# A change to a kernel

A Trainium2 kernel in raw Bass for eight cores. Each change is traced through the code before it is run; then its result is given, and at the end why.

## The inputs

From the reference program:

~~~python
kernel_name = 'mk_seq_preln_d1_jaxref_2048_43f538'
~~~

The reference program's inputs, by name, type and shape, before any split over the cores:

~~~text
L0_attn_x: float32 [4, 2048, 2048]
L0_attn_w_dq: float32 [2048, 768]
L0_attn_g_q: float32 [768]
L0_attn_w_uq: float32 [768, 3072]
L0_attn_w_dkv: float32 [2048, 512]
L0_attn_w_kr: float32 [2048, 64]
L0_attn_g_kv: float32 [512]
L0_attn_w_uk: float32 [512, 2048]
L0_attn_w_uv: float32 [512, 2048]
L0_attn_w_o: float32 [2048, 2048]
L0_ffn_wq_gate: int32 [5632, 2048]
L0_ffn_s_gate: float32 [5632]
L0_ffn_wq_up: int32 [5632, 2048]
L0_ffn_s_up: float32 [5632]
L0_ffn_wq_down: int32 [2048, 5632]
L0_ffn_s_down: float32 [2048]
~~~

## The kernel

This version passes the check below. Parts that the changes do not touch are left out, as marked.

~~~python
import math
import numpy as np
import ml_dtypes
import concourse.bass as bass
import concourse.mybir as mybir
from concourse.bass_utils import run_bass_kernel_spmd
F32 = mybir.dt.float32
BF16 = mybir.dt.bfloat16
I32 = mybir.dt.int32
AF = mybir.ActivationFunctionType
ALU = mybir.AluOpType
AX = mybir.AxisListType
S = 2048
DM = 2048
H = 16
NOPE = 128
RD = 64
VD = 128
QL = 768
KVL = 512
HID = 5632
NQ = 1024
NT = 16
SCALE = float(1.0 / math.sqrt(192.0))
LN_EPS = 1e-5
RMS_EPS = 1e-6
MAGIC = 8388608.0
NH = HID // 128
TOP = 229344
BASE = TOP - 200 * 1024
STG = 4
RING = 12
AHEAD = 8
SLOTS = 11
PIECES = 4 * NH
UNITS = 24
NU = H * UNITS
KRING = 3
LOOK = 2
LAG = 3
PRING = 6
ORDER = ((0, 0), (0, 1), (0, 2), (0, 3), (0, 4), (1, 0), (0, 5), (1, 1), (0, 6), (1, 2), (0, 7), (1, 3),
         (1, 8), (1, 9), (1, 10), (1, 11), (1, 4), (1, 12), (1, 5), (1, 13), (1, 6), (1, 14), (1, 7), (1, 15))
FIRST = (0, 5)
LAST = (10, 23)
KEY_STEPS = (2, 7, 12, 17)
NORM_STEPS = (20, 21, 22, 23)
BOUND_STEP = 8
TURN_STEPS = (16, 30)
ROOT_BITS = float(0x1FBD1DF5)
C_HI = 6.28125
C_MID = float(np.float32(2 * np.pi - C_HI))
C_LO = float(np.float64(2 * np.pi) - np.float64(C_HI) - np.float64(np.float32(C_MID)))
INV2PI = float(1.0 / (2 * np.pi))
LOG1E4_32 = float(np.log(10000.0) / 32.0)
class Count:
    def __init__(self, nc, name, table):
        self.guard = nc.semaphore(name)
        self.h = self.guard.__enter__()
        self.name, self.table, self.n = name, table, 0
    def up(self, *key, by=1):
        self.n += by
        self.table[(self.name,) + key] = self.n
        return self.h, by
    def dma(self, *key):
        return self.up(*key, by=16)
    def also(self, *key):
        self.table[(self.name,) + key] = self.n
    def at(self, *key):
        return self.h, self.table.get((self.name,) + key, 1)
    def now(self):
        return self.h, self.n
class Alloc:
    def __init__(self, nc):
        self.nc = nc
        self.guards = {}
        self.order = {}
        self.k = 0
    def put(self, name, g):
        t = g.__enter__()
        self.guards[name] = g
        self.order[name] = self.k
        self.k += 1
        return t
    def sb(self, name, shape, dt, side=None):
        return self.put(name, self.nc.sbuf_tensor("%s__%d" % (name, self.k), shape, dt, side=side))
    def ps(self, name, shape, dt=F32):
        return self.put(name, self.nc.psum_tensor("%s__%d" % (name, self.k), shape, dt))
    def free(self, *names):
        for name in sorted(names, key=lambda n: -self.order[n]):
            self.guards.pop(name).__exit__(None, None, None)
            self.order.pop(name)
class Mem:
    pass
def dram(nc):
    d = Mem()
    def inp(name, shape, dt=F32):
        return nc.dram_tensor(name, shape, dt, kind="ExternalInput").ap()
    d.x_own = inp("x_own", [NQ, DM])
    d.x_oth = inp("x_oth", [NQ, DM])
    d.pos = inp("pos", [128, NT])
    d.second = inp("second", [128, 1])
    d.w_kvr = inp("w_kvr", [128, 16, KVL + RD])
    d.w_cq = inp("w_cq", [128, 16, QL])
    d.g_q_b = inp("g_q_b", [128, QL])
    d.g_kv_b = inp("g_kv_b", [128, KVL])
    d.w_uq_pe = inp("w_uq_pe", [128, 6, 1024])
    d.w_uq_no = inp("w_uq_no", [2, 128, 6, 1024])
    d.w_uk = inp("w_uk", [4, 128, 4, 512])
    d.w_uv = inp("w_uv", [128, 4, H * VD])
    d.w_o = inp("w_o", [H * VD, DM])
    d.wg = inp("wg", [NH, 128, DM], I32)
    d.s_gate_t = inp("s_gate_t", [128, NH])
    d.wu = inp("wu", [NH, 128, DM], I32)
    d.s_up_t = inp("s_up_t", [128, NH])
    d.wd = inp("wd", [4, 11, 128, 2048], I32)
    d.s_down_b = inp("s_down_b", [128, DM])
    d.y_out = nc.dram_tensor("y", [NQ, DM], F32, kind="ExternalOutput").ap()
    d.x1_scr = nc.dram_tensor("x1_scr", [NQ, DM], F32, kind="Internal").ap()
    return d
def memory(nc):
    al, m = Alloc(nc), Mem()
    m.al = al
    sb, ps = al.sb, al.ps
    def at(name, shape, dt, kb):
        return nc.alloc_sbuf_tensor_at(name, shape, dt, offset=BASE + int(kb * 1024))
    m.iden = sb("iden", [128, 128], BF16)
    m.pick = sb("pick", [128, 255], BF16)
    m.mask = sb("mask", [128, 128], BF16)
    m.ones16 = sb("ones16", [64, 16], BF16)
    m.rec = [sb("rec%d" % i, [128, 2, 2], F32) for i in range(2)]
    m.epsln = sb("epsln", [128, 1], F32)
    m.epsrms = sb("epsrms", [128, 1], F32)
    m.sgate_c = sb("sgate_c", [128, NH], F32)
    m.sup_c = sb("sup_c", [128, NH], F32)
    m.pos = sb("pos", [128, NT], F32)
    m.second = sb("second", [128, 1], F32)
    m.invf = sb("invf", [128, 32], F32)
    m.invfr = sb("invfr", [128, 32], F32)
    m.st = [sb("st%d" % i, [128, 32], F32) for i in range(3)]
    m.st2 = [sb("st2%d" % i, [128, 32], F32) for i in range(2)]
    m.rs = [sb("rs%d" % i, [128, 8], F32) for i in range(2)]
    m.warm = sb("warm", [128, 1], F32)
    m.qs = sb("qs", [128, 8, 16], BF16)
    m.qsf = sb("qsf", [128, 2, 16], F32)
    m.kmx = sb("kmx", [128, 32], F32)
    m.ra = sb("ra", [128, 4, 32], F32)
    m.kvn = [at("kvn%d" % i, [128, KVL + RD], BF16, -2.75 + 1.125 * i) for i in range(2)]
    m.x = [at("x%d" % i, [128, DM], F32, 8 * i if i < 4 else 140 + 8 * (i - 4)) for i in range(6)]
    m.ta, m.tk, m.t1, m.t2 = [at("trig%d" % i, [128, NT, 32], F32, 32 + 2 * i) for i in range(4)]
    m.cqn = [at("cqn%d" % i, [128, QL], BF16, 156 + 1.5 * i) for i in range(2)]
    m.gq = at("gq", [128, QL], F32, 159)
    m.idif = at("idif", [128, 128], F32, 46)
    m.mdif = at("mdif", [128, 64], F32, 46.5)
    m.v = at("v", [128, H, 16, VD + 1], BF16, -0.5)
    m.wo_sb = at("wo_sb", [128, 16, DM], BF16, 0)
    m.kvT = at("kvT", [128, 4, S], BF16, 64)
    m.kpe = at("kpe", [65, S], BF16, 80)
    m.cqT = at("cqT", [128, 6, NQ], BF16, 84)
    m.cos = at("cos", [128, NT, 32], F32, 96)
    m.sin = at("sin", [128, NT, 32], F32, 98)
    m.wcq = at("wcq", [128, 16, QL], BF16, 100)
    m.wq = [at("wq%d" % i, [128, 6, 1024], BF16, 100 + 12 * i) for i in range(3)]
    m.wuv = at("wuv", [128, 4, H * VD], BF16, 124)
    m.h = [at("h%d" % i, [128, DM], BF16, 164 + 4 * i) for i in range(2)]
    m.hT = [at("hT%d" % i, [128, 16, 128], BF16, 172 + 4 * i) for i in range(2)]
    m.gkv = at("gkv", [128, KVL], F32, 198)
    m.wkvr = at("wkvr", [128, 16, KVL + RD], BF16, 180)
    m.qa = at("qa", [128, 32, 32], F32, 152)
    m.qb = at("qb", [128, 32, 32], F32, 156)
    m.qr = [at("qr%d" % i, [128, H, 2, 32], BF16, 160 + 2 * i) for i in range(2)]
    m.qrs = [at("qrs%d" % i, [128, H, RD], BF16, 164 + 2 * i) for i in range(2)]
    m.qsq = [at("qsq%d" % i, [128, 512], BF16, 96 + 2 * i) for i in range(2)]
    m.q = at("q", [128, H, NQ], BF16, 136)
    m.qpe = at("qpe", [65, H, NQ], BF16, 168)
    m.kno = [at("kno%d" % i, [128, S], BF16, 108 + 4 * i if i < 2 else 88) for i in range(KRING)]
    m.pen = at("pen", [128, 512], F32, 116)
    m.sums = at("sums", [128, 512], F32, 118)
    m.bnd = at("bnd", [16, NQ], BF16, -2.5)
# ... lines 180 to 186 left out
    m.x1t = [at("x1t%d" % i, [128, DM], F32, 64 + 8 * i) for i in range(2)]
    m.h2 = [at("h2%d" % i, [128, DM], BF16, 192 + 4 * i) for i in range(2)]
    m.xc = [at("xc%d" % i, [128, 8, 512], BF16, 80 + 8 * i) for i in range(7)]
    m.stg = [at("stg%d" % i, [128, 1024], I32, 168 + 4 * i) for i in range(STG)]
    m.b12 = at("b12", [128, 1024], BF16, 184)
# ... lines 192 to 222 left out
    al.free("ps_cx0", "ps_f", "ps_s2", "ps_s1", "ps_s0", "ps_cx1")
    m.ps_t2 = ps("ps_t2", [128, 16, 128], BF16)
    m.ps_o = [ps("ps_o%d" % i, [128, 512]) for i in range(6)]
    al.free("ps_t2", *["ps_o%d" % i for i in range(6)])
    m.ps_m = [None] * 8
    for i in (6, 7, 0, 1, 2, 3, 4, 5):
# ... lines 229 to 237 left out
        def c(name):
            self.every.append(Count(nc, name, table))
            return self.every[-1]
# ... lines 241 to 256 left out
    def leave(self):
        for c in reversed(self.every):
            c.guard.__exit__(None, None, None)
def x_slot(n):
    return n % 4 if n < 8 else 4 + n % 2
def kv_bank(m, n):
    return m.ps_v[0] if n < 8 and n % 2 else m.ps_kv
def turned_count(s, n):
    return s.act if n < 8 else s.dve
def head_of(u):
    return u // UNITS
def slot_of(u):
    return ORDER[u % UNITS][0]
def block_of(u):
    return ORDER[u % UNITS][1]
def first_of(u):
    return u % UNITS in FIRST
def last_of(u):
    return u % UNITS in LAST
def pass_of(u):
    return 2 * head_of(u) + slot_of(u)
def last_unit(p):
    return p // 2 * UNITS + LAST[p % 2]
def is_masked(u):
    return slot_of(u) == 0 or block_of(u) >= 8
def start_of(u):
    return 64 * (block_of(u) % 8) if is_masked(u) else 0
def ready(s, u):
    return s.pool.at("masked", u) if is_masked(u) else s.act.at("exp", u)
def key_step(i):
    return KEY_STEPS.index(i % UNITS) if head_of(i) < H - LOOK and i % UNITS in KEY_STEPS else None
def norm_step(i):
    return NORM_STEPS.index(i % UNITS) if head_of(i) < H - LOOK and i % UNITS in NORM_STEPS else None
def turn_step(i):
    if i % UNITS == TURN_STEPS[0]:
        return 2 * head_of(i)
    if i >= UNITS and i % UNITS == TURN_STEPS[1] - UNITS:
        return 2 * head_of(i) - 1
    return None
PEN, KEYS, NORMS = range(3)
TASKS = []
# ... lines 298 to 302 left out
TASK_HEAD = H - len(TASKS) // 2
def task_event(j):
    kind, h, n = TASKS[j]
    return {PEN: ("pe sums", n), KEYS: ("k", h, n), NORMS: ("k sums", h)}[kind]
def sync_program(e, d, m, s):
    def rows(n):
        src = d.x_oth if n < 8 else d.x_own
        e.dma_start(out=m.x[x_slot(n)][:, :], in_=src[(n % 8) * 128:(n % 8 + 1) * 128, :]).then_inc(*s.x_in[x_slot(n)].dma(n))
# ... lines 311 to 328 left out
def gpsimd_program(e, d, m, s):
# ... lines 330 to 350 left out
    for t in range(8):
        b = t % 2
        e.wait_ge(*s.dve.at("q products", t))
        if t >= 2:
            e.wait_ge(*s.pe.at("q turned", t - 2))
            e.wait_ge(*s.act.at("q pe squares", t - 2))
        e.tensor_tensor(m.qr[b][:, :, 0, :], qa[:, :, 0, :], qb[:, :, 1, :], ALU.subtract).then_inc(*pool.up("q lower", t))
        e.tensor_tensor(m.qr[b][:, :, 1, :], qa[:, :, 1, :], qb[:, :, 0, :], ALU.add).then_inc(*pool.up("q rotated", t))
    def key_weights(g):
        e.dma_start(out=m.wuk[g % 2][:, :, :], in_=d.w_uk[g, :, :, :]).then_inc(*s.wuk_in[g % 2].dma(g))
# ... lines 361 to 371 left out
    def out_rows(c):
        e.dma_start(out=m.wo_sb[:, c, :], in_=d.w_o[c * 128:(c + 1) * 128, :]).then_inc(*s.wo_in[c].dma("o"))
# ... lines 374 to 392 left out
def tensor_program(t, d, m, s):
    pe = s.pe
    def turn(n):
        t.wait_ge(*s.act.at("h", n))
        if n == 0:
            t.wait_ge(*s.dve.at("identity"))
        else:
            t.wait_ge(*s.dve.at("hT", n - 1))
            t.wait_ge(*s.act.at("hT", n - 1))
        for c in range(16):
            i = t.transpose(m.ps_h[:, c, :], m.h[n % 2][:, c * 128:(c + 1) * 128], m.iden[:, :])
            if c in (7, 15):
                i.then_inc(*pe.up("turned", n, c // 8))
    def project_kv(n):
        t.wait_ge(*s.dve.at("hT", n))
        t.wait_ge(*s.act.at("hT", n))
        if n >= 2:
            t.wait_ge(*s.dve.at("kv", n - 2 if n < 9 else n - 1))
        for c in range(16):
            if n == 0 and c % 4 == 0:
                t.wait_ge(*s.wkvr_in[c // 4].at("kvr"))
            i = t.matmul(kv_bank(m, n)[:, :], m.hT[n % 2][:, c, :], m.wkvr[:, c, 0:KVL], start=(c == 0), stop=(c == 15))
        i.then_inc(*pe.up("kv", n))
    def project_rest(n):
# ... lines 417 to 419 left out
        if n >= 8:
            if n > 8:
                t.wait_ge(*s.dve.at("cq", n - 1))
            for c in range(16):
                if n == 8 and c % 4 == 0:
                    t.wait_ge(*s.wcq_in[c // 4].at("cq"))
                t.matmul(m.ps_cq[:, 0:512], hT[:, c, :], m.wcq[:, c, 0:512], start=(c == 0), stop=(c == 15))
# ... lines 427 to 430 left out
    def turn_kv(n):
        t.wait_ge(*s.dve.at("kv", n))
        t.wait_ge(*s.dve.at("k rotated", n))
        if n > 8:
            t.wait_ge(*s.dve.at("cqT", n - 1))
        elif n:
            t.wait_ge(*s.act.at("kvT", n - 1))
        for c in range(4):
            t.transpose(m.ps_t[:, c, :], m.kvn[n % 2][:, c * 128:(c + 1) * 128], m.iden[:, :])
        t.transpose(m.ps_t[0:64, 4, :], m.kvn[n % 2][:, KVL:KVL + RD], m.iden[:, :]).then_inc(*pe.up("kv turned", n))
    def turn_cq(n):
        t.wait_ge(*s.dve.at("cq", n))
        t.wait_ge(*s.dve.at("kvT", n))
        for c in range(6):
            i = t.transpose(m.ps_t[:, c, :], m.cqn[n % 2][:, c * 128:(c + 1) * 128], m.iden[:, :])
        i.then_inc(*pe.up("cq turned", n))
    def values(pair, part):
        t.wait_ge(*s.dve.at("kvT", 8 + pair))
# ... lines 449 to 484 left out
    def rotated_part(n):
# ... lines 486 to 492 left out
        for c in range(6):
            for half in range(2):
                i = t.matmul(qp[:, half * 512:(half + 1) * 512], m.cqT[:, c, n * 128:(n + 1) * 128],
                             m.wq[0][:, c, half * 512:(half + 1) * 512], start=(c == 0), stop=(c == 5))
        i.then_inc(*pe.up("q pe", n))
    def turn_queries(n):
        t.wait_ge(*s.pool.at("q rotated", n))
        if n:
            t.wait_ge(*s.act.at("q pe", n - 1))
        rows = m.qr[n % 2][:, :, :, :].rearrange("p h two f -> p h (two f)")
        for h in range(H):
            i = t.transpose(m.ps_qt[:, h, :], rows[:, h, :], m.iden[:, :])
        i.then_inc(*pe.up("q turned", n))
    def query_half(h, n):
            if h % 8 == 0 and n == 0:
                t.wait_ge(*s.wq_in[1 + h // 8].at("no", h // 8))
            j = 2 * h + n
# ... lines 510 to 525 left out
    def query_norms(h):
        if h == 8:
            t.wait_ge(*s.act.at("q length", 0))
        for n in range(2):
            t.wait_ge(*s.act.at("q squares", h, n))
            t.matmul(m.ps_nq[:, n * 512:(n + 1) * 512], m.pick[:, 127 - h:255 - h], m.qsq[n][:, :],
                     start=(h % 8 == 0), stop=(h % 8 == 7)).then_inc(*pe.up("q norms", h, n))
    def rotated_norms(g):
        t.wait_ge(*s.dve.at("q pe sums", 7))
        for n in range(8):
            t.matmul(m.ps_nq[0:16, n * 128:(n + 1) * 128], m.qs[:, n, :], m.iden[:, :], start=False, stop=False)
    def project_keys(h, n, out):
        g = h // 4
        if h % 4 == 0 and n == 0:
            t.wait_ge(*s.wuk_in[g % 2].at(g))
        for c in range(4):
            i = t.matmul(out, m.wuk[g % 2][:, c, (h % 4) * 128:(h % 4 + 1) * 128], m.kvT[:, c, n * 512:(n + 1) * 512],
                         start=(c == 0), stop=(c == 3))
        i.then_inc(*pe.up("k", h, n))
    def key_norms(h, n, out, squares):
        t.wait_ge(*s.dve.at("k squares", h, n))
        r = 127 - 32 * n - h
        t.matmul(out, m.pick[:, r:r + 128], squares, start=(n == 0), stop=(n == 3)).then_inc(*pe.up("k norms", h, n))
# ... lines 549 to 583 left out
    for i in range(NU + LAG):
# ... lines 585 to 622 left out
        for j in range(a0 // 128, 4):
            i_mm = t.matmul(m.ps_cx[b][:, j // 2, j % 2 * (VD + 1):(j % 2 + 1) * (VD + 1)], m.p[:, u % PRING, j * 128:(j + 1) * 128],
                            m.v[:, h, kc, :], start=first_of(u) and j % 2 == 0, stop=last_of(u) and j == 3,
                            skip_group_check=True)
        i_mm.then_inc(*pe.up("values", u))
    tensor_second(t, d, m, s)
def turn_context(t, m, s, p):
    t.wait_ge(*s.dve.at("ctx rows", p))
    for j in range(4):
        c = 256 * (j // 2 * 4 + 3) + j % 2 * 128
        i = t.transpose(m.ps_cx[p % 2][:, :, :].rearrange("p b c -> p (b c)").bitcast(BF16)[:, c:c + 128],
                        m.cxn[p % 2][:, j * 128:(j + 1) * 128], m.iden[:, :])
    i.then_inc(*s.pe.up("ctx turned", p))
def vector_program(v, d, m, s):
    dve = s.dve
    def after():
        v.wait_ge(*dve.now())
# ... lines 640 to 679 left out
    def turned_left(n):
        v.wait_ge(*s.pe.at("turned", n, 0))
        if n >= 2:
            v.wait_ge(*s.pe.at("projected", n - 2))
        v.tensor_copy(m.hT[n % 2][:, 0:8, :], m.ps_h[:, 0:8, :]).then_inc(*dve.up("hT", n))
    def kv_rows(n):
        rs = m.rs[n % 2]
        v.wait_ge(*s.act.at("kv dev", n))
        v.reciprocal(rs[:, 4:5], rs[:, 2:3]).then_inc(*dve.up("kv rdev", n))
        after()
        if n >= 2:
            v.wait_ge(*s.pe.at("kv turned", n - 2))
        v.scalar_tensor_tensor(m.kvn[n % 2][:, 0:KVL], kv_bank(m, n)[:, :], rs[:, 4:5], m.gkv[:, :],
                               ALU.mult, ALU.mult).then_inc(*dve.up("kv", n))
    def rotate_key(n):
        v.wait_ge(*(s.act.at("cq dev", n) if n >= 8 else s.pe.at("projected", n)))
        kr = m.ps_cq[:, QL:QL + RD].rearrange("p (two f) -> p two f", two=2)
        v.tensor_tensor(m.ra[:, 0:2, :], kr, m.cos[:, n, :].unsqueeze(1).to_broadcast([128, 2, 32]), ALU.mult).then_inc(*dve.up("k cos", n))
        v.tensor_tensor(m.ra[:, 2:4, :], kr, m.sin[:, n, :].unsqueeze(1).to_broadcast([128, 2, 32]), ALU.mult).then_inc(*dve.up("k sin", n))
        after()
        v.tensor_sub(m.kvn[n % 2][:, KVL:KVL + 32], m.ra[:, 0, :], m.ra[:, 3, :]).then_inc(*dve.up("k lower", n))
        v.tensor_add(m.kvn[n % 2][:, KVL + 32:KVL + 64], m.ra[:, 1, :], m.ra[:, 2, :]).then_inc(*dve.up("k rotated", n))
    def cq_rows(n):
        rs = m.rs[n % 2]
        v.reciprocal(rs[:, 5:6], rs[:, 3:4]).then_inc(*dve.up("cq rdev", n))
        after()
        if n >= 10:
            v.wait_ge(*s.pe.at("cq turned", n - 2))
        v.scalar_tensor_tensor(m.cqn[n % 2][:, :], m.ps_cq[:, 0:QL], rs[:, 5:6], m.gq[:, :],
                               ALU.mult, ALU.mult).then_inc(*dve.up("cq", n))
    def cq_columns(n):
        v.wait_ge(*s.pe.at("cq turned", n))
        v.tensor_copy(m.cqT[:, :, (n - 8) * 128:(n - 7) * 128], m.ps_t[:, 0:6, :]).then_inc(*dve.up("cqT", n))
    def value_rows(n):
        kc, hg = n // 4, n % 4
        v.wait_ge(*s.pe.at("v", n))
        v.tensor_copy(m.v[:, hg * 4:(hg + 1) * 4, kc, 0:VD], m.ps_v[0][:, :].rearrange("p (h f) -> p h f", h=4)).then_inc(*dve.up("v", n))
# ... lines 717 to 720 left out
    v.wait_ge(*s.act.at("trig"))
    v.tensor_mul(m.tk[:, :, :], m.tk[:, :, :], m.t2[:, :, :]).then_inc(*dve.up("half sine"))
    after()
    v.tensor_scalar(m.tk[:, :, :], m.tk[:, :, :], 2.0, None, ALU.mult).then_inc(*dve.up("sine 2"))
    v.tensor_scalar(m.t2[:, :, :], m.t1[:, :, :], -2.0, 1.0, ALU.mult, ALU.add).then_inc(*dve.up("cosine 2"))
    after()
    v.tensor_mul(m.t1[:, :, :], m.tk[:, :, :], m.t2[:, :, :]).then_inc(*dve.up("half sine 4"))
    after()
    v.tensor_mul(m.t2[:, :, :], m.tk[:, :, :], m.tk[:, :, :]).then_inc(*dve.up("sine 2 squared"))
# ... lines 730 to 769 left out
    def query_sums(n):
        v.wait_ge(*s.act.at("q pe squares", n))
        v.reduce_sum(m.qsf[:, n % 2, :], m.qrs[n % 2][:, :, :], AX.X).then_inc(*dve.up("q pe sums of", n))
        after()
        v.tensor_copy(m.qs[:, n, :], m.qsf[:, n % 2, :]).then_inc(*dve.up("q pe sums", n))
    def query_rows(h):
        v.wait_ge(*s.pe.at("q", 2 * h))
        v.tensor_copy(m.q[:, h, 0:512], m.ps_q[0 if h < 8 else (2 * h) % 4][:, :]).then_inc(*dve.up("q", 2 * h))
# ... lines 778 to 789 left out
    def key_rows(h, n, ps):
        v.wait_ge(*s.pe.at("k", h, n))
        v.tensor_copy(m.kno[h % KRING][:, n * 512:(n + 1) * 512], ps).then_inc(*dve.up("k", h, n))
    def key_squares(h, n, out):
        after()
        v.tensor_tensor(out, m.kno[h % KRING][:, n * 512:(n + 1) * 512], m.kno[h % KRING][:, n * 512:(n + 1) * 512],
                        ALU.mult).then_inc(*dve.up("k squares", h, n))
    def key_sums(h, ps):
        v.wait_ge(*s.pe.at("k norms", h, 3))
        v.wait_ge(*dve.at("pe sums", 3))
        v.tensor_tensor(m.sums[:, :], ps, m.pen[:, :], ALU.add).then_inc(*dve.up("k sums", h))
    def key_max(h):
        after()
        v.reduce_max(m.kmx[:, 0:1], m.sums[:, :], AX.X).then_inc(*dve.up("k max", h, 0))
        after()
        for n in range(1, 4):
            v.tensor_copy(m.kmx[0:16, n:n + 1], m.kmx[32 * n:32 * n + 16, 0:1]).then_inc(*dve.up("k max", h, n))
# ... lines 807 to 845 left out
    def normalise(p):
        v.wait_ge(*s.pe.at("values", last_unit(p)))
        cx = m.ps_cx[p % 2][:, :, 0:2 * (VD + 1)].rearrange("p b (t c) -> p b t c", c=VD + 1)
        v.reciprocal(m.rec[p % 2][:, :, :], cx[:, :, :, VD]).then_inc(*dve.up("one over sum", p))
        after()
        if p >= 2:
            v.wait_ge(*s.pe.at("ctx turned", p - 2))
        v.tensor_tensor(m.cxn[p % 2][:, :].rearrange("p (b t c) -> p b t c", b=2, t=2), cx[:, :, :, 0:VD],
                        m.rec[p % 2][:, :, :].unsqueeze(3).to_broadcast([128, 2, 2, VD]), ALU.mult).then_inc(*dve.up("ctx rows", p))
    def context_columns(p):
        h, sl = p // 2, p % 2
        v.wait_ge(*s.pe.at("ctx turned", p))
        v.tensor_copy(m.q[:, h, sl * 512:(sl + 1) * 512].rearrange("p (b c) -> p b c", b=2),
                      m.ps_cx[sl][:, :, :].rearrange("p b c -> p (b c)").bitcast(BF16).rearrange("p (b c) -> p b c", b=2)[:, :, 768:1024]
                      ).then_inc(*dve.up("ctx", p))
    for i in range(NU + LAG):
# ... lines 862 to 866 left out
        if n is not None:
            key_rows(hk, n, m.ps_f[:, :])
        if i >= LAG and last_of(i - LAG):
            normalise(pass_of(i - LAG))
        if n is not None:
            key_squares(hk, n, m.ksq[n][:, :])
        n = norm_step(i)
        if n == 3:
            key_sums(hk, m.ps_f[:, :])
        if i % UNITS == BOUND_STEP and LOOK < hk <= H:
            key_max(hk - 1)
            bound(hk - 1)
    context_columns(2 * H - 1)
    vector_second(v, d, m, s)
def kv_columns(copy, e, m, s, count, n):
    off, c0 = (64, n * 256) if n < 8 else (0, (n - 8) * 256)
    e.wait_ge(*s.pe.at("kv turned", n))
    copy(m.kvT[:, :, c0:c0 + 256].rearrange("p c (b k) -> p c b k", b=2)[:, :, :, off:off + 64],
         m.ps_t[:, 0:4, :].rearrange("p c (b k) -> p c b k", b=2)).then_inc(*count.up("kvT rows", n))
    copy(m.kpe[0:64, c0:c0 + 256].rearrange("p (b k) -> p b k", b=2)[:, :, off:off + 64],
         m.ps_t[0:64, 4, :].rearrange("p (b k) -> p b k", b=2)).then_inc(*count.up("kvT", n))
def scalar_program(a, d, m, s):
    act = s.act
    def after():
        a.wait_ge(*act.now())
# ... lines 892 to 895 left out
    def deviation(n):
        st = m.st[n % 3]
        a.wait_ge(*s.dve.at("var", n))
        a.activation(st[:, 26:27], st[:, 25:26], AF.Sqrt, bias=m.epsln[:, 0:1]).then_inc(*act.up("dev", n))
    def normalise(n):
        st = m.st[n % 3]
        a.wait_ge(*s.dve.at("shift", n))
        if n >= 2:
            a.wait_ge(*s.pe.at("turned", n - 2, 1))
        a.activation(m.h[n % 2][:, :], m.x[x_slot(n)][:, :], AF.Identity, bias=st[:, 28:29], scale=st[:, 27:28]).then_inc(*act.up("h", n))
    def turned_right(n):
        a.wait_ge(*s.pe.at("turned", n, 1))
        if n >= 2:
            a.wait_ge(*s.pe.at("projected", n - 2))
        a.activation(m.hT[n % 2][:, 8:16, :], m.ps_h[:, 8:16, :], AF.Copy).then_inc(*act.up("hT", n))
    def copy(out, in_):
        return a.activation(out, in_, AF.Copy)
    def kv_root(n):
        rs = m.rs[n % 2]
        a.wait_ge(*s.pe.at("kv", n))
        if n >= 2:
            a.wait_ge(*s.pe.at("kv turned", n - 2))
        a.activation(m.kvn[n % 2][:, 0:KVL], kv_bank(m, n)[:, :], AF.Square, accum_out=rs[:, 0:1]).then_inc(*act.up("kv squares", n))
        after()
        a.activation(rs[:, 2:3], rs[:, 0:1], AF.Sqrt, scale=1.0 / KVL, bias=m.epsrms[:, 0:1]).then_inc(*act.up("kv dev", n))
    def cq_root(n):
        rs = m.rs[n % 2]
        a.wait_ge(*s.pe.at("projected", n))
        if n >= 10:
            a.wait_ge(*s.pe.at("cq turned", n - 2))
        a.activation(m.cqn[n % 2][:, :], m.ps_cq[:, 0:QL], AF.Square, accum_out=rs[:, 1:2]).then_inc(*act.up("cq squares", n))
        after()
        a.activation(rs[:, 3:4], rs[:, 1:2], AF.Sqrt, scale=1.0 / QL, bias=m.epsrms[:, 0:1]).then_inc(*act.up("cq dev", n))
    def value_rows(n):
        kc, hg = n // 4, n % 4
        a.wait_ge(*s.pe.at("v", n))
        a.activation(m.v[:, hg * 4:(hg + 1) * 4, kc, 0:VD], m.ps_v[1][:, :].rearrange("p (h f) -> p h f", h=4), AF.Copy).then_inc(*act.up("v", n))
# ... lines 933 to 966 left out
    def rotated_squares(n):
        a.wait_ge(*s.pool.at("q rotated", n))
        if n >= 2:
            a.wait_ge(*s.dve.at("q pe sums", n - 2))
        a.activation(m.qrs[n % 2][:, :, :], m.qr[n % 2][:, :, :, :].rearrange("p h two f -> p h (two f)"),
                     AF.Square).then_inc(*act.up("q pe squares", n))
    def rotated_columns(n):
        a.wait_ge(*s.pe.at("q turned", n))
        a.activation(m.qpe[0:64, :, n * 128:(n + 1) * 128], m.ps_qt[:, :, :], AF.Copy).then_inc(*act.up("q pe", n))
    def query_rows(h):
        a.wait_ge(*s.pe.at("q", 2 * h + 1))
        a.activation(m.q[:, h, 512:1024], m.ps_q[1 if h < 8 else (2 * h + 1) % 4][:, :], AF.Copy).then_inc(*act.up("q", 2 * h + 1))
        for n in (1, 0):
            if n:
                after()
            else:
                a.wait_ge(*s.dve.at("q", 2 * h))
            if h:
                a.wait_ge(*s.pe.at("q norms", h - 1, n))
            a.activation(m.qsq[n][:, :], m.q[:, h, n * 512:(n + 1) * 512], AF.Square).then_inc(*act.up("q squares", h, n))
# ... lines 987 to 995 left out
    def rotated_key_squares(n):
        a.activation(m.kpe_sq[:, n * 512:(n + 1) * 512], m.kpe[0:64, n * 512:(n + 1) * 512], AF.Square).then_inc(*act.up("k pe squares", n))
# ... lines 998 to 1016 left out
BLOCKS = ((1, 1), (0, 1), (0, 0), (1, 0))
B22, B12, B11, B21 = range(4)
M5, M3, M1, M2, M4, M6, M7 = range(7)
NM = NH
OUT = {"c12": (0, 1), "c21": (1, 0), "c22": (1, 1), "c11": (0, 0)}
BANKS_Y = (4, 5, 6, 7, 2, 3, 0, 1)
def piece_cast(s, n):
    return s.act if n < PIECES else s.dve
def slot(m, i, r):
    return m.wc[(7 * i + r) % SLOTS]
def product_bank(m, i, r):
    return m.ps_m[(5 * i + {M6: M3, M7: M1}.get(r, r)) % 8]
def sync_second(e, d, m, s):
    def weights(n):
        if n == 0:
            e.wait_ge(*s.pe.at("values", NU - 1))
        if n >= STG:
            e.wait_ge(*piece_cast(s, n - STG).at("cast", n - STG))
        if n < PIECES:
            i, (a, b) = n // 4, BLOCKS[n % 4]
            src = (d.wu if i % 2 else d.wg)[i // 2 * 2 + b, :, a * 1024:(a + 1) * 1024]
        else:
            t, half = (n - PIECES) // 2, (n - PIECES) % 2
            src = d.wd[t // 11, t % 11, :, half * 1024:(half + 1) * 1024]
        e.dma_start(out=m.stg[n % STG][:, :], in_=src).then_inc(*s.stg_in[n % STG].dma(n))
    for tt in range(8):
# ... lines 1043 to 1053 left out
def gpsimd_second(e, d, m, s):
    for tt in range(8):
# ... lines 1056 to 1058 left out
    e.wait_ge(*s.x1_out[1].at(7))
    e.wait_ge(*s.pe.at("m", NM - 1, M7))
    e.dma_start(out=m.sdbc[:, :], in_=d.s_down_b).then_inc(*s.s_down_in.dma("s_down"))
    for ds in range(4):
        for tt in range(8):
            i = ds * 8 + tt
            b = i % 4
            if i >= 4:
# ... lines 1067 to 1069 left out
            e.dma_start(out=m.x1r[b][:, :],
                        in_=d.x1_scr[tt * 128:(tt + 1) * 128, ds * 512:(ds + 1) * 512]).then_inc(*s.x1_in[b].dma(i))
    for i in range(28, 32):
        b = i % 4
        e.wait_ge(*s.dve.at("y", i))
        e.dma_start(out=d.y_out[(i % 8) * 128:(i % 8 + 1) * 128, 1536:2048], in_=m.y1[b][:, :]).then_inc(*s.y_out[b].dma(i))
    for i in range(28, 32):
        e.wait_ge(*s.y_out[i % 4].at(i))
def o_bank(tt, ds):
    return (tt * 4 + ds) % 6
def tensor_second(t, d, m, s):
    pe = s.pe
    def turn(tt):
        t.wait_ge(*s.act.at("ln2 h left", tt))
        if tt:
            t.wait_ge(*s.dve.at("left read", tt - 1))
            t.wait_ge(*s.act.at("right", tt - 1))
        for c in range(16):
            if c == 8:
                t.wait_ge(*s.act.at("ln2 h", tt))
            i = t.transpose(m.ps_t2[:, c, :], m.h2[tt % 2][:, c * 128:(c + 1) * 128], m.iden[:, :])
            if c in (7, 15):
                i.then_inc(*pe.up("h2 turned", tt, c // 8))
    def out_part(n, c):
        tt, ds = n // 4, n % 4
        return t.matmul(m.ps_o[n % 6][:, :], m.q[:, c, tt * 128:(tt + 1) * 128],
                        m.wo_sb[:, c, ds * 512:(ds + 1) * 512], start=(c == 0), stop=(c == 15))
    for n in range(6):
        if n == 4:
            t.wait_ge(*s.dve.at("ctx", 2 * H - 2))
        if n == 0:
            t.wait_ge(*s.dve.at("ctx", 2 * 13))
        for c in range(14):
            if n == 0:
                t.wait_ge(*s.wo_in[c].at("o"))
            out_part(n, c)
    turn_context(t, m, s, 2 * H - 1)
    for n in range(6):
        for c in (14, 15):
            if n == 0:
                t.wait_ge(*s.dve.at("ctx", 2 * c))
                t.wait_ge(*s.wo_in[c].at("o"))
            i = out_part(n, c)
        i.then_inc(*pe.up("o", n // 4, n % 4))
    t.wait_ge(*s.dve.at("ctx", 2 * H - 1))
    for n in range(6, 32):
        t.wait_ge(*s.dve.at("x1", (n - 6) // 4, (n - 6) % 4))
        for c in range(16):
            i = out_part(n, c)
        i.then_inc(*pe.up("o", n // 4, n % 4))
        if n == 7 or n > 7 and n % 4 == 1:
            turn(n // 4 - 1)
    def product(i, r):
        if r in (M5, M2):
            t.wait_ge(*s.act.at("cast", 4 * i + (B22 if r == M5 else B11)))
        else:
            t.wait_ge(*s.dve.at("mix", i, r))
        n = 5 * i + r - 8
        if r == M6:
            t.wait_ge(*s.dve.at("c12", i))
        elif r == M7:
            t.wait_ge(*s.dve.at("c22 part", i))
        elif n >= 0:
            if n % 5 == M5:
                t.wait_ge(*s.act.at("c5", n // 5))
            elif n % 5 == M3:
                t.wait_ge(*s.dve.at("c22", n // 5))
            elif n % 5 == M1:
                t.wait_ge(*s.dve.at("c11", n // 5))
            elif n % 5 == M2:
                t.wait_ge(*s.act.at("c2", n // 5))
            else:
                t.wait_ge(*s.dve.at("c21", n // 5))
        fresh = r not in (M6, M7)
        for c in range(8):
            j = t.matmul(product_bank(m, i, r)[:, :], slot(m, i, r)[:, c * 128:(c + 1) * 128], m.xc[r][:, c, :],
                         start=(fresh and c == 0), stop=(c == 7), skip_group_check=not fresh)
        j.then_inc(*pe.up("m", i, r))
    t.wait_ge(*s.dve.at("x1", 7, 3))
    t.wait_ge(*s.dve.at("tok sum", 3))
    product(0, M5)
    product(0, M3)
    turn(7)
    t.wait_ge(*s.dve.at("cross sum", 7))
    product(0, M1)
    t.wait_ge(*s.dve.at("left read", 7))
    product(0, M2)
    t.wait_ge(*s.act.at("right", 7))
    product(0, M4)
    product(0, M6)
    t.wait_ge(*s.dve.at("cross less", 7))
    product(0, M7)
    for i in range(1, NM):
        product(i, M5)
        product(i, M3)
        product(i, M1)
        product(i, M2)
        product(i, M4)
        product(i, M6)
        product(i, M7)
    for ds in range(4):
        g0 = PIECES + ds * 22
        def part(s0, s1, tt):
            for sec in range(s0, s1):
                for j in range(2):
                    hc = sec * 2 + j
                    i = t.matmul(m.ps_y[BANKS_Y[tt]][:, :], m.act[hc][:, tt * 128:(tt + 1) * 128],
                                 m.ring[(g0 - PIECES + sec) % RING][:, j * 512:(j + 1) * 512], start=(hc == 0), stop=(hc == NH - 1))
            return i
        for sec in range(4):
            t.wait_ge(*s.dve.at("cast", g0 + sec))
        for tt in range(8):
            if ds:
                t.wait_ge(*s.dve.at("y", (ds - 1) * 8 + tt))
            elif tt == 0:
                t.wait_ge(*s.dve.at("c11", NM - 2))
            elif tt == 3:
                t.wait_ge(*s.act.at("c5", NM - 1))
            elif tt == 4:
                t.wait_ge(*s.act.at("c2", NM - 1))
            elif tt == 5:
                t.wait_ge(*s.dve.at("c21", NM - 1))
            elif tt == 6:
                t.wait_ge(*s.dve.at("c22", NM - 1))
            elif tt == 7:
                t.wait_ge(*s.dve.at("c11", NM - 1))
            i = part(0, 4, tt)
        i.then_inc(*pe.up("used", g0))
        for sec in range(1, 4):
            pe.also("used", g0 + sec)
        for sec in range(4, 18):
            t.wait_ge(*s.dve.at("cast", g0 + sec))
            for j in range(2):
                hc = sec * 2 + j
                for tt in range(8):
                    i = t.matmul(m.ps_y[BANKS_Y[tt]][:, :], m.act[hc][:, tt * 128:(tt + 1) * 128],
                                 m.ring[(g0 - PIECES + sec) % RING][:, j * 512:(j + 1) * 512], start=False, stop=False)
            i.then_inc(*pe.up("used", g0 + sec))
        for sec in range(18, 22):
            t.wait_ge(*s.dve.at("cast", g0 + sec))
        if ds == 0:
            t.wait_ge(*s.dve.at("act", NM - 1, "c11"))
        for tt in range(8):
            part(18, 22, tt).then_inc(*pe.up("y", ds * 8 + tt))
        for sec in range(18, 22):
            pe.also("used", g0 + sec)
def vector_second(v, d, m, s):
    dve = s.dve
    def after():
        v.wait_ge(*dve.now())
    def cast(n):
        j = n - PIECES
        v.wait_ge(*s.stg_in[n % STG].at(n))
        if j >= RING:
            v.wait_ge(*s.pe.at("used", n - RING))
        else:
            v.wait_ge(*s.pe.at("m", NM - 1, (M5, M3, M1)[j // 4]))
        v.tensor_scalar(m.ring[j % RING][:, :], m.stg[n % STG][:, :], -128.0, None, ALU.add).then_inc(*dve.up("cast", n))
    def left_first(tt):
        half, cols = tt // 4, slice(tt % 4 * 128, (tt % 4 + 1) * 128)
        turned, x11 = m.ps_t2[:, 0:8, :], m.xc[M3][:, :, cols]
        v.wait_ge(*s.pe.at("h2 turned", tt, 0))
        if half == 0:
            v.tensor_copy(x11, turned).then_inc(*dve.up("left read", tt))
        else:
            v.tensor_sub(m.xc[M6][:, :, cols], turned, x11).then_inc(*dve.up("left less", tt))
    def left_rest(tt):
        half, cols = tt // 4, slice(tt % 4 * 128, (tt % 4 + 1) * 128)
        turned = m.ps_t2[:, 0:8, :]
        x11, x22, less = m.xc[M3][:, :, cols], m.xc[M4][:, :, cols], m.xc[M7][:, :, cols]
        v.wait_ge(*s.act.at("right", tt))
        if half == 0:
            v.wait_ge(*dve.at("left read", tt))
            v.tensor_add(m.xc[M5][:, :, cols], x11, less).then_inc(*dve.up("tok sum", tt))
            return
        v.tensor_add(m.xc[M1][:, :, cols], x11, x22).then_inc(*dve.up("cross sum", tt))
        v.tensor_add(m.xc[M2][:, :, cols], turned, x22).then_inc(*dve.up("left read", tt))
        v.tensor_sub(less, less, x22).then_inc(*dve.up("cross less", tt))
    def blend(i, r):
        if i >= NM:
            return
        b11, b22 = slot(m, i, M2), slot(m, i, M5)
        x, y, op, casts = {M3: (m.b12, b22, ALU.subtract, (B22, B12)), M1: (b11, b22, ALU.add, (B22, B11)),
                           M4: (m.b21, b11, ALU.subtract, (B11, B21)), M6: (b11, m.b12, ALU.add, (B12, B11)),
                           M7: (m.b21, b22, ALU.add, (B22, B21))}[r]
        v.wait_ge(*s.act.at("cast", 4 * i + casts[1]))
        n = 7 * i + r - SLOTS
        if n >= 0:
            v.wait_ge(*s.pe.at("m", n // 7, n % 7))
        elif r >= 2:
            v.wait_ge(*s.pe.at("o", 7, 3))
            if r >= 6 or i:
                v.wait_ge(*s.pe.at("h2 turned", 7, 1))
        v.tensor_tensor(slot(m, i, r)[:, :], x[:, :], y[:, :], op).then_inc(*dve.up("mix", i, r))
    def gated(i, which, c):
        if i % 2 == 0:
            return
        a, b = OUT[which]
        hc = i // 2 * 2 + b
        after()
        v.wait_ge(*s.act.at("silu", i - 1, which))
        v.scalar_tensor_tensor(m.act[hc][:, a * 512:(a + 1) * 512], c[:, :], m.sup_c[:, hc:hc + 1],
                               m.gate[:, b, a * 512:(a + 1) * 512], ALU.mult, ALU.mult).then_inc(*dve.up("act", i, which))
    for tt in range(8):
        b = tt % 2
        st = m.st2[b]
        for ds in range(4):
            v.wait_ge(*s.pe.at("o", tt, ds))
            if ds == 0:
                v.wait_ge(*s.xr_in[b].at("ln2", tt))
            xp = m.x1t[b][:, ds * 512:(ds + 1) * 512]
            v.tensor_add(xp, m.ps_o[o_bank(tt, ds)][:, :], xp).then_inc(*dve.up("x1", tt, ds))
            v.wait_ge(*dve.now())
            v.bn_stats(st[:, ds * 6:(ds + 1) * 6], xp).then_inc(*dve.up("x1 stats", tt, ds))
            if tt >= 2 and ds == 2:
                left_first(tt - 1)
                left_rest(tt - 1)
        v.wait_ge(*dve.now())
        v.bn_aggr(st[:, 24:26], st[:, 0:24]).then_inc(*dve.up("ln2 var", tt))
        if tt == 1:
            left_first(0)
        v.wait_ge(*s.act.at("ln2 dev", tt))
        v.reciprocal(st[:, 27:28], st[:, 26:27]).then_inc(*dve.up("ln2 rdev", tt))
        v.wait_ge(*dve.now())
        v.tensor_scalar(st[:, 28:29], st[:, 24:25], st[:, 27:28], -1.0, ALU.mult, ALU.mult).then_inc(*dve.up("ln2 shift", tt))
        if tt == 1:
            left_rest(0)
        if tt == 4:
            blend(0, M3)
    left_first(7)
    blend(0, M1)
    left_rest(7)
    blend(0, M4)
    blend(0, M6)
    blend(0, M7)
    for i in range(NM):
        c5 = m.c5[i % 2]
        v.wait_ge(*s.pe.at("m", i, M3))
        v.wait_ge(*s.act.at("c5", i))
        if i >= 2 and i % 2:
            v.wait_ge(*s.act.at("silu", i - 1, "c12"))
        v.tensor_add(m.c3[:, :], product_bank(m, i, M3)[:, :], c5[:, :]).then_inc(*dve.up("c12", i))
        blend(i + 1, M3)
        blend(i + 1, M1)
        if i == NM - 1:
            cast(PIECES)
            cast(PIECES + 1)
        gated(i, "c12", m.c3)
        v.wait_ge(*s.act.at("c2", i))
        if i % 2:
            v.wait_ge(*s.act.at("silu", i - 1, "c22"))
        v.tensor_sub(m.c1[:, :], product_bank(m, i, M1)[:, :], m.c2[:, :]).then_inc(*dve.up("c22 part", i))
        blend(i + 1, M4)
        if i == NM - 1:
            cast(PIECES + 2)
            cast(PIECES + 3)
        v.wait_ge(*s.pe.at("m", i, M4))
        v.tensor_sub(c5[:, :], product_bank(m, i, M4)[:, :], c5[:, :]).then_inc(*dve.up("c11 part", i))
        v.tensor_add(m.c2[:, :], product_bank(m, i, M4)[:, :], m.c2[:, :]).then_inc(*dve.up("c21", i))
        gated(i, "c21", m.c2)
        blend(i + 1, M6)
        if i == NM - 1:
            cast(PIECES + 4)
            cast(PIECES + 5)
        v.wait_ge(*s.pe.at("m", i, M6))
        v.wait_ge(*dve.at("c22 part", i))
        v.tensor_add(m.c1[:, :], product_bank(m, i, M6)[:, :], m.c1[:, :]).then_inc(*dve.up("c22", i))
        gated(i, "c22", m.c1)
        blend(i + 1, M7)
        v.wait_ge(*s.pe.at("m", i, M7))
        v.wait_ge(*dve.at("c11 part", i))
        v.tensor_add(c5[:, :], product_bank(m, i, M7)[:, :], c5[:, :]).then_inc(*dve.up("c11", i))
        gated(i, "c11", c5)
    cast(PIECES + 6)
    cast(PIECES + 7)
    v.wait_ge(*s.s_down_in.at("s_down"))
    for ds in range(4):
        for sec in range(22):
            n = PIECES + ds * 22 + sec + AHEAD
            if n < PIECES + 88:
                cast(n)
        for tt in range(8):
            i = ds * 8 + tt
            b = i % 4
            v.wait_ge(*s.pe.at("y", i))
            if i >= 4:
                v.wait_ge(*s.y_out[b].at(i - 4))
            v.tensor_mul(m.y1[b][:, :], m.ps_y[BANKS_Y[tt]][:, :], m.sdbc[:, ds * 512:(ds + 1) * 512]).then_inc(*dve.up("scaled", i))
            v.wait_ge(*s.x1_in[b].at(i))
            v.wait_ge(*dve.now())
            v.tensor_add(m.y1[b][:, :], m.y1[b][:, :], m.x1r[b][:, :]).then_inc(*dve.up("y", i))
def scalar_second(a, d, m, s):
    act = s.act
    def right(tt):
        a.wait_ge(*s.pe.at("h2 turned", tt, 1))
        out = m.xc[M7] if tt < 4 else m.xc[M4]
        a.activation(out[:, :, tt % 4 * 128:(tt % 4 + 1) * 128], m.ps_t2[:, 8:16, :], AF.Copy).then_inc(*act.up("right", tt))
    def cast(i, j):
        if i >= NM:
            return
        n = 4 * i + j
        a.wait_ge(*s.stg_in[n % STG].at(n))
        if j == B12:
            out = m.b12
            if i:
                a.wait_ge(*s.dve.at("mix", i - 1, M6))
        elif j == B21:
            out = m.b21
            if i:
                a.wait_ge(*s.dve.at("mix", i - 1, M7))
        else:
            r = M5 if j == B22 else M2
            out = slot(m, i, r)
            k = 7 * i + r - SLOTS
            if k >= 0:
                a.wait_ge(*s.pe.at("m", k // 7, k % 7))
                if k % 7 == M2:
                    a.wait_ge(*s.dve.at("mix", k // 7, M6))
            elif i:
                a.wait_ge(*s.pe.at("h2 turned", 7, 1))
            elif r == M2:
                a.wait_ge(*s.pe.at("o", 7, 3))
        a.activation(out[:, :], m.stg[n % STG][:, :], AF.Copy, bias=-128.0).then_inc(*act.up("cast", n))
    def silu(i, which, c):
        if i % 2:
            return
        ta, b = OUT[which]
        a.wait_ge(*s.dve.at(which, i))
        if i:
            a.wait_ge(*s.dve.at("act", i - 1, which))
        a.activation(m.gate[:, b, ta * 512:(ta + 1) * 512], c[:, :], AF.Silu,
                     scale=m.sgate_c[:, i + b:i + b + 1]).then_inc(*act.up("silu", i, which))
    for tt in range(8):
        b = tt % 2
        st = m.st2[b]
        if tt >= 2:
            right(tt - 1)
        a.wait_ge(*s.dve.at("ln2 var", tt))
        a.activation(st[:, 26:27], st[:, 25:26], AF.Sqrt, bias=m.epsln[:, 0:1]).then_inc(*act.up("ln2 dev", tt))
        a.wait_ge(*s.dve.at("ln2 shift", tt))
        if tt >= 2:
            a.wait_ge(*s.pe.at("h2 turned", tt - 2, 1))
        a.activation(m.h2[b][:, 0:1024], m.x1t[b][:, 0:1024], AF.Identity, bias=st[:, 28:29],
                     scale=st[:, 27:28]).then_inc(*act.up("ln2 h left", tt))
        a.activation(m.h2[b][:, 1024:2048], m.x1t[b][:, 1024:2048], AF.Identity, bias=st[:, 28:29],
                     scale=st[:, 27:28]).then_inc(*act.up("ln2 h", tt))
        if tt == 1:
            right(0)
        if tt in (2, 3):
            cast(0, tt - 2)
    cast(0, B11)
    right(7)
    cast(0, B21)
    for i in range(NM):
        c5 = m.c5[i % 2]
        a.wait_ge(*s.pe.at("m", i, M5))
        if i >= 2 and i % 2:
            a.wait_ge(*s.dve.at("act", i - 2, "c11"))
        elif i >= 2:
            a.wait_ge(*act.at("silu", i - 2, "c11"))
        else:
            a.wait_ge(*s.x1_out[0].at(6))
            a.wait_ge(*s.x1_out[1].at(7))
        a.activation(c5[:, :], product_bank(m, i, M5)[:, :], AF.Copy).then_inc(*act.up("c5", i))
        cast(i + 1, B22)
        cast(i + 1, B12)
        cast(i + 1, B11)
        silu(i, "c12", m.c3)
        cast(i + 1, B21)
        a.wait_ge(*s.pe.at("m", i, M2))
        if i and i % 2 == 0:
            a.wait_ge(*s.dve.at("act", i - 1, "c21"))
        elif i:
            a.wait_ge(*act.at("silu", i - 1, "c21"))
        a.activation(m.c2[:, :], product_bank(m, i, M2)[:, :], AF.Copy).then_inc(*act.up("c2", i))
        silu(i, "c21", m.c2)
        silu(i, "c22", m.c1)
        silu(i, "c11", c5)
def lay_out(table):
    nc = bass.Bass("TRN2", target_bir_lowering=False)
    d, m, s = dram(nc), memory(nc), Signals(nc, table)
    with nc.Block() as block:
        block.sync(lambda e: sync_program(e, d, m, s))
        block.tensor(lambda e: tensor_program(e, d, m, s))
        block.vector(lambda e: vector_program(e, d, m, s))
        block.scalar(lambda e: scalar_program(e, d, m, s))
        block.gpsimd(lambda e: gpsimd_program(e, d, m, s))
    s.leave()
    return nc
def build_nc():
    table = {}
    lay_out(table)
    return lay_out(table)
def up_tiles(w):
    w = np.asarray(w, dtype=np.int32).reshape(NH, 128, 16, 128)
    return np.ascontiguousarray(w.transpose(0, 3, 2, 1)).reshape(NH, 128, DM)
def down_tiles(w):
    w = np.asarray(w, dtype=np.int32).reshape(4, 512, 11, 4, 128)
    return np.ascontiguousarray(w.transpose(0, 2, 4, 3, 1)).reshape(4, 11, 128, 2048)
_cache = {}
def kernel(**inputs):
    f = lambda k: np.ascontiguousarray(np.asarray(inputs[k], dtype=np.float32))
    rows_of = lambda k, c: np.ascontiguousarray(k.reshape(c, 128, -1).transpose(1, 0, 2))
    wide = lambda k: np.ascontiguousarray(np.broadcast_to(f(k).reshape(1, -1), (128, f(k).size)))
    x = f("L0_attn_x")
    w_uq = f("L0_attn_w_uq").reshape(QL, H, NOPE + RD)
    w_kr = f("L0_attn_w_kr")
    w = {
        "w_kvr": rows_of(np.concatenate([f("L0_attn_w_dkv"), w_kr], axis=1), 16),
        "w_cq": rows_of(f("L0_attn_w_dq"), 16),
        "w_uq_pe": rows_of(np.ascontiguousarray(w_uq[:, :, NOPE:]).reshape(QL, H * RD), 6),
        "w_uq_no": np.stack([rows_of(np.ascontiguousarray(w_uq[:, i * 8:(i + 1) * 8, :NOPE]).reshape(QL, 1024), 6) for i in range(2)]),
        "w_uk": np.stack([rows_of(f("L0_attn_w_uk")[:, i * 512:(i + 1) * 512], 4) for i in range(4)]),
        "w_uv": rows_of(f("L0_attn_w_uv"), 4),
        "w_o": f("L0_attn_w_o"),
        "g_q_b": wide("L0_attn_g_q"),
        "g_kv_b": wide("L0_attn_g_kv"),
        "s_gate_t": np.ascontiguousarray(f("L0_ffn_s_gate").reshape(44, 128).T),
        "s_up_t": np.ascontiguousarray(f("L0_ffn_s_up").reshape(44, 128).T),
        "s_down_b": wide("L0_ffn_s_down"),
        "wg": up_tiles(inputs["L0_ffn_wq_gate"]),
        "wu": up_tiles(inputs["L0_ffn_wq_up"]),
        "wd": down_tiles(inputs["L0_ffn_wq_down"]),
    }
    if "nc" not in _cache:
        _cache["nc"] = build_nc()
# ... lines 1496 to 1499 left out
    for core in range(8):
        b, half = core // 2, core % 2
        own, oth = strips[:, half, :].reshape(-1), strips[:, 1 - half, :].reshape(-1)
        sels.append((b, own))
        m = dict(w)
        m["x_own"] = np.ascontiguousarray(x[b][own])
        m["x_oth"] = np.ascontiguousarray(x[b][oth])
        m["pos"] = np.ascontiguousarray(np.concatenate([oth, own]).reshape(NT, 128).T.astype(np.float32))
        m["second"] = np.full((128, 1), half, dtype=np.float32)
        in_maps.append(m)
    res = run_bass_kernel_spmd(nc, in_maps, core_ids=list(range(8)))
    y = np.empty((4, S, DM), dtype=np.float32)
    for core in range(8):
# ... lines 1513 to 1516 left out
~~~

## The check

Each version is built for the chip and then run in the instruction-level simulator with its race detector on. The run must end, and the outputs must be finite and agree with the reference within bounds. A version can fail by a data race, a semaphore race, a deadlock, NaN or inf, wrong values, a read of memory that it has not written, or a refusal by the build. The simulator fills memory that was never written with NaN and refuses most reads of bytes that still belong to an earlier tile.

## Change 1, to the kernel above

~~~diff
--- before.py
+++ after.py
@@ -46,7 +46,7 @@
 KEY_STEPS = (2, 7, 12, 17)
 NORM_STEPS = (20, 21, 22, 23)
 BOUND_STEP = 8
-TURN_STEPS = (16, 30)
+TURN_STEPS = (19, 30)
 ROOT_BITS = float(0x1FBD1DF5)
 C_HI = 6.28125
 C_MID = float(np.float32(2 * np.pi - C_HI))
@@ -1225,25 +1225,22 @@
         else:
             v.wait_ge(*s.pe.at("m", NM - 1, (M5, M3, M1)[j // 4]))
         v.tensor_scalar(m.ring[j % RING][:, :], m.stg[n % STG][:, :], -128.0, None, ALU.add).then_inc(*dve.up("cast", n))
-    def left_first(tt):
+    def combine(tt):
         half, cols = tt // 4, slice(tt % 4 * 128, (tt % 4 + 1) * 128)
-        turned, x11 = m.ps_t2[:, 0:8, :], m.xc[M3][:, :, cols]
+        upper, lower = m.ps_t2[:, 0:8, :], m.ps_t2[:, 8:16, :]
+        x11, x22, less = m.xc[M3][:, :, cols], m.xc[M4][:, :, cols], m.xc[M7][:, :, cols]
         v.wait_ge(*s.pe.at("h2 turned", tt, 0))
         if half == 0:
-            v.tensor_copy(x11, turned).then_inc(*dve.up("left read", tt))
-        else:
-            v.tensor_sub(m.xc[M6][:, :, cols], turned, x11).then_inc(*dve.up("left less", tt))
-    def left_rest(tt):
-        half, cols = tt // 4, slice(tt % 4 * 128, (tt % 4 + 1) * 128)
-        turned = m.ps_t2[:, 0:8, :]
-        x11, x22, less = m.xc[M3][:, :, cols], m.xc[M4][:, :, cols], m.xc[M7][:, :, cols]
-        v.wait_ge(*s.act.at("right", tt))
-        if half == 0:
+            v.tensor_copy(x11, upper).then_inc(*dve.up("left read", tt))
+            v.wait_ge(*s.act.at("right", tt))
             v.wait_ge(*dve.at("left read", tt))
             v.tensor_add(m.xc[M5][:, :, cols], x11, less).then_inc(*dve.up("tok sum", tt))
             return
-        v.tensor_add(m.xc[M1][:, :, cols], x11, x22).then_inc(*dve.up("cross sum", tt))
-        v.tensor_add(m.xc[M2][:, :, cols], turned, x22).then_inc(*dve.up("left read", tt))
+        v.tensor_sub(m.xc[M6][:, :, cols], upper, x11).then_inc(*dve.up("left less", tt))
+        v.wait_ge(*s.pe.at("h2 turned", tt, 1))
+        v.tensor_add(m.xc[M1][:, :, cols], lower, x11).then_inc(*dve.up("cross sum", tt))
+        v.wait_ge(*s.act.at("right", tt))
+        v.tensor_add(m.xc[M2][:, :, cols], upper, x22).then_inc(*dve.up("left read", tt))
         v.tensor_sub(less, less, x22).then_inc(*dve.up("cross less", tt))
     def blend(i, r):
         if i >= NM:
@@ -1281,24 +1278,20 @@
             v.tensor_add(xp, m.ps_o[o_bank(tt, ds)][:, :], xp).then_inc(*dve.up("x1", tt, ds))
             v.wait_ge(*dve.now())
             v.bn_stats(st[:, ds * 6:(ds + 1) * 6], xp).then_inc(*dve.up("x1 stats", tt, ds))
-            if tt >= 2 and ds == 2:
-                left_first(tt - 1)
-                left_rest(tt - 1)
+            if tt >= 2 and ds == 1:
+                combine(tt - 1)
         v.wait_ge(*dve.now())
         v.bn_aggr(st[:, 24:26], st[:, 0:24]).then_inc(*dve.up("ln2 var", tt))
-        if tt == 1:
-            left_first(0)
         v.wait_ge(*s.act.at("ln2 dev", tt))
         v.reciprocal(st[:, 27:28], st[:, 26:27]).then_inc(*dve.up("ln2 rdev", tt))
         v.wait_ge(*dve.now())
         v.tensor_scalar(st[:, 28:29], st[:, 24:25], st[:, 27:28], -1.0, ALU.mult, ALU.mult).then_inc(*dve.up("ln2 shift", tt))
         if tt == 1:
-            left_rest(0)
+            combine(0)
         if tt == 4:
             blend(0, M3)
-    left_first(7)
     blend(0, M1)
-    left_rest(7)
+    combine(7)
     blend(0, M4)
     blend(0, M6)
     blend(0, M7)
@@ -1362,6 +1355,8 @@
     act = s.act
     def right(tt):
         a.wait_ge(*s.pe.at("h2 turned", tt, 1))
+        if tt >= 4:
+            a.wait_ge(*s.dve.at("cross sum", tt))
         out = m.xc[M7] if tt < 4 else m.xc[M4]
         a.activation(out[:, :, tt % 4 * 128:(tt % 4 + 1) * 128], m.ps_t2[:, 8:16, :], AF.Copy).then_inc(*act.up("right", tt))
     def cast(i, j):
~~~

### Trace

1. Hunks in order.
 - `TURN_STEPS` goes from (16, 30) to (19, 30): `turn_step` returns pass 2h three units later. It concerns `m.ps_cx[0]`, `m.cxn[0]`, `m.q[:, h, 0:512]`, and the events "ctx turned" and "ctx".
 - `left_first` and `left_rest` become `combine`. "cross sum" now adds `lower` (`m.ps_t2[:, 8:16, :]`) to `x11`, and it runs before the wait for "right".
 - In the `tt` loop, `combine(tt - 1)` runs at `ds == 1` instead of 2; `combine(0)` runs after "ln2 shift"; `combine(7)` runs after `blend(0, M1)`.
 - ACT `right(tt)` waits for DVE "cross sum" when `tt >= 4`.

2. Turn step, producers. For head h, slot 0 ends at unit 10 (`LAST = (10, 23)`), so its `normalise` runs on DVE at i % 24 = 13 and raises "ctx rows". `turn_context` at 19 waits for that event, six iterations later. For h = 0 this is i = 19. For h = 15 it is i = 379, inside `range(NU + LAG)` = 387, so pass 30 is still turned in the loop. The second branch is unaffected: 30 - 24 = 6, returning `2 * head_of(i) - 1`.

3. Turn step, consumers. Do the next values for slot 0 arrive first? Unit 24's values matmul is issued at i = 27, after 19. `normalise(2h+2)` runs at i = 37 of the same numbering and waits for `s.pe.at("ctx turned", p - 2)`, raised at 19. `context_columns` overwrites `m.q[:, h, 0:512]`, whose last score use is unit 10. The out projection waits for `s.dve.at("ctx", 2 * H - 2)` before `n == 4` writes and, for c = 14 and 15, for `ctx` 28 and 30. The vector loop's call to `context_columns` and the values-side wait are in left-out lines. The printed order puts no user of either buffer between 16 and 19.

4. Could PE and DVE lock at step 19? PE needs DVE's iteration 13; DVE's column copy needs PE's iteration 19. The key work at 17 precedes both and the norms at 20 to 23 follow. The printed dependencies all point backward in iteration number or, for DVE's waits on PE, to the same iteration.

5. PSUM shape of the new read. `ps_t2` is [128, 16, 128] BF16, 4096 bytes per partition. Slices 0:8 and 8:16 are 2048 bytes each, one bank apiece. `lower` and `x11` are both [128, 8, 128], BF16, starting at partition 0. The Trainium skill's PSUM page allows VectorE one PSUM tensor input and reads at any dtype; here there is exactly one, and the output is SBUF, so the narrow-write rule does not arise.

6. Bank conflicts. That page also says two engines on one bank and quadrant collide even when both only read. DVE's "cross sum" and ACT's `right` now both read the second bank. For tt = 4 to 7, ACT has `a.wait_ge(*s.dve.at("cross sum", tt))` ahead of its read, so DVE finishes first. For tt = 0 to 3, DVE reads only `upper`, so no wait is needed. Against PE: DVE reads `lower` after `s.pe.at("h2 turned", tt, 1)`. The earlier "left less" touches only the first bank, whose eight transposes are covered by event 0.

7. Overwriting by the next turn. `turn(tt)` waits for "left read" tt-1 and "right" tt-1. Within `combine`, "cross sum" precedes "left read" on the one DVE count, so reaching the latter covers the read of `lower`. After tt = 7, PE waits for "cross sum" 7 before M1, "left read" 7 before M2 and "right" 7 before M4; products of i = 0 use `ps_m` 0 to 4. `ps_m` 6 and 7, allocated first after `ps_t2` is freed, are reached at i = 1.

8. Values. Old: x11 + x22, where x22 is ACT's BF16 copy of `lower`. New: `lower` + x11 directly. The operands carry equal values, so M1 is unchanged. "left less" and M2 keep their formulas. `x22` is read by M2 and "cross less" only after `s.act.at("right", tt)`. `x11` columns were written in `combine(tt - 4)`, with several `dve.now()` waits since.

9. New circular wait? ACT `right(4)` runs at the head of ACT's tt = 5 and needs "cross sum" 4. DVE makes that at tt = 5, ds = 1. Before it DVE needs "o" (5,0) and (5,1), n = 20 and 21, plus the `xr_in` load. PE issues `turn(4)` immediately after n = 21 (`n % 4 == 1`, 21 // 4 - 1 = 4). That turn needs "ln2 h left" 4, produced in ACT's tt = 4 from DVE's tt = 4, plus "left read" 3 and "right" 3. Nothing there needs ACT to have passed `right(4)`. "cross sum" precedes DVE's wait for "right", so the pair is a chain.

10. Does moving to ds = 1 wait too early elsewhere? For tt = 2, `turn(1)` follows n = 9, which is "o" (2,1), exactly the last product DVE has consumed. For tt = 7, `turn(6)` follows n = 29, "o" (7,1). While DVE waits, PE does not depend on a later x1: n = 29 waits for x1 (5,3). First trip: `turn(0)` follows n = 7, "o" (1,3); `combine(0)` comes after "ln2 shift" 1, which ACT needs before `right(0)`. Had `combine(0)` come before the shift, DVE would have waited on ACT and ACT on DVE; it does not.

11. The tail. DVE runs `blend(0, M1)` then `combine(7)`. The blend waits for cast B11, which ACT issues before `right(7)` and which needs only its staging load and "o" 7,3. PE does M5, M3, then `turn(7)`: mix M3 was made at tt = 4, cast B22 at ACT's tt = 2, and "left read" 6 and "right" 6 come from tt = 7. DVE then makes "cross sum" 7, ACT copies, DVE finishes. `cast(0, B21)` follows `right(7)`, and `blend(0, M4)` follows `combine(7)`. The blend's `slot` M1 is r = 2, below the `r >= 6` case that guards `h2`, and its own "o" wait remains.

12. Removed waits. The "right" wait used to precede M1's write; M1 is now written after "h2 turned" tt,1, itself later than the attention reads. "left less" and M6 keep their count order under "left read" 7, which PE awaits before M6.

13. Weighing. No printed line leaves an access unordered. The riskiest new access is DVE's read of `ps_t2[:, 8:16, :]` in the bank that ACT copies, closed by `a.wait_ge(*s.dve.at("cross sum", tt))`. The remaining doubt is the left-out loop lines around the turn step. The version is expected to pass.

Verdict before the run: it passes the check (chance of passing: 90 in 100).

### Result

The version passed the check. It also gave the right result on a Trainium2 chip.

## Why change 1 passed

A near version failed with a data race:

~~~text
PsumBankConflict: PSUM bank conflict (core 0): DVE READ(ps_t2__47) and the earlier Activation READ(ps_t2__47) both use PSUM bank 1, partitions 0-31, and nothing orders them: the earlier instruction is Activation instruction #624 and engine DVE is only synchronized with Activation instructions through #623.
Prior Instruction I-17232 : ACT Activation out=[dt.bfloat16@xc4_118_set:[[4096, 128], [512, 8], [1, 128]]] in=[dt.bfloat16@ps_t2__47_set+1024:[[2048, 128], [1, 1024]], 0, 1, 0] func=ActivationFunctionType.Copy  update:S[act_done]++1
[cut]
~~~

From that version to this one:

~~~diff
--- before.py
+++ after.py
@@ -1356,4 +1356,6 @@
     def right(tt):
         a.wait_ge(*s.pe.at("h2 turned", tt, 1))
+        if tt >= 4:
+            a.wait_ge(*s.dve.at("cross sum", tt))
         out = m.xc[M7] if tt < 4 else m.xc[M4]
         a.activation(out[:, :, tt % 4 * 128:(tt % 4 + 1) * 128], m.ps_t2[:, 8:16, :], AF.Copy).then_inc(*act.up("right", tt))
~~~

The change makes VectorE read the second half of `ps_t2` directly: `v.tensor_add(m.xc[M1][:, :, cols], lower, x11)`, where `lower` is `m.ps_t2[:, 8:16, :]`. ScalarE's `right(tt)` copies the same 2048 bytes per partition. Both are released by one event, "h2 turned" tt,1, so without more they may read the bank together.

The rule comes from the message and agrees with the Trainium skill's PSUM page: two engines on one bank and quadrant must be ordered, reads against reads included.

In this version `if tt >= 4:` with `a.wait_ge(*s.dve.at("cross sum", tt))` makes ScalarE start after VectorE's add has completed. VectorE reaches that add without waiting for "right" of the same tile, so the wait closes no cycle. For tt below 4 VectorE reads only `upper`, so no wait is needed.

The near version lacks those two lines. Its message names VectorE reading `ps_t2__47` against ScalarE instruction #624, a Copy from `ps_t2__47_set+1024` into `xc4`, with VectorE synchronized only through #623. That is `right` at a tile of the second half (`m.xc[M4]`) and, on VectorE's side, the "cross sum" add, its only read of that half of `ps_t2`. The kernel before the change kept the engines apart because VectorE took `x22` from SBUF and never read that half of `ps_t2`.

The trace in hindsight. The forecast was right. Step 6 decided it: it named the bank that both engines read, cited read-against-read collisions, and closed it with the "cross sum" wait; steps 9 and 11 then showed that the wait makes no cycle. Steps 3 and 4 rested partly on left-out loop lines around `turn_context` and `context_columns`; the pass and the right result on the chip settle that doubt for this version, as they do the moved `combine` calls.

To carry over. When an engine starts reading a PSUM bank that another engine also reads after the same TensorE event, look for a wait that orders the two reads, and check that the engine being waited for can reach its read without the one that waits.
